# A change to a kernel

A Trainium2 kernel in Tile for eight cores. Each change is traced through the code before it is run; then its result is given, and at the end why.

## The inputs

From the reference program:

~~~python
kernel_name = 'mk_flamingo_gated_d1_seqx_r4_f5d297'
~~~

The reference program's inputs, by name, type and shape, before any split over the cores:

~~~text
x: bfloat16 [4, 512, 512]
ctx_512: bfloat16 [4, 512, 128]
g_xattn: bfloat16 [1]
g_ffn: bfloat16 [1]
L0_xattn_W: bfloat16 [1, 256]
L0_xattn_b: bfloat16 [1]
L0_ffn_w1: bfloat16 [1408, 512]
L0_ffn_w2: bfloat16 [1408, 512]
L0_ffn_w3: bfloat16 [512, 1408]
~~~

## The kernel

This version passes the check below.

~~~python
from concourse import bass, mybir
from concourse.replica_groups import get_cc_xor_peer_info
ACT = mybir.ActivationFunctionType
OP = mybir.AluOpType
AX = mybir.AxisListType
BF = mybir.dt.bfloat16
F32 = mybir.dt.float32
F16 = mybir.dt.float16
I16 = mybir.dt.int16
P = 128
D = 512
H = 1408
NJ = 11
NW = 1408 * 512
MAGIC = 1536.0
def input_shard_spec():
    return {
        "x": (("core_a", "core_b"), "hbm", None),
        "ctx_512": (("core_a", "core_b"), None, None),
    }
def kernel(tc, ins, outs):
    nc = tc.nc
    V, S, G, T, SP = nc.vector, nc.scalar, nc.gpsimd, nc.tensor, nc.sync
    out = outs[0]
    out_rows = out.rearrange("b s d -> (b s) d")
    groups = [list(range(8))]
    units = [(0, 2), (2, 4), (4, 6), (6, 8), (8, 10), (10, 11)]
    cgroups = [(0, 4), (4, 8), (8, 11)]
    from contextlib import ExitStack
    with ExitStack() as es:
        sb = es.enter_context(tc.sbuf_pool(name="sb", bufs=1))
        ps = es.enter_context(tc.psum_pool(name="ps", bufs=1))
        def st(shape, dt, name):
            return sb.tile(shape, dt, name=name)
        xb = st([P, 2, D], BF, "xb")
        xv = ins["x"][0].rearrange("(t p) d -> p t d", p=P)
        SP.dma_start(out=xb[:, 0, :], in_=xv[:, 0, :])
        ctxn = st([P, 4, P], BF, "ctxn")
        S.dma_start(out=ctxn[:], in_=ins["ctx_512"][0].rearrange("(q p) c -> p q c", p=P))
        pid = G.partition_id()
        ctxo = st([P, 2, P], BF, "ctxo")
        G.dma_start(
            out=ctxo[:],
            in_=ins["ctx_512"][0, bass.ds((pid % 2) * 256, 256), :].rearrange("(q p) c -> p q c", p=P),
        )
        wsh = st([P, 3, 704], BF, "wsh")
        for i, nm in enumerate(("L0_ffn_w1", "L0_ffn_w2", "L0_ffn_w3")):
            flat = ins[nm].rearrange("a b -> (a b)")
            G.dma_start(
                out=wsh[:, i, :],
                in_=flat[bass.ds(pid * (NW // 8), NW // 8)].rearrange("(p f) -> p f", p=P),
            )
        wcol = st([P, 2], BF, "wcol")
        S.dma_start(out=wcol[:, 0:1], in_=ins["L0_xattn_W"][0, 0:P].rearrange("(p o) -> p o", o=1))
        S.dma_start(out=wcol[:, 1:2], in_=ins["L0_xattn_W"][0, P : 2 * P].rearrange("(p o) -> p o", o=1))
        gsb = st([P, 3], BF, "gsb")
        for i, nm in enumerate(("g_xattn", "g_ffn", "L0_xattn_b")):
            S.dma_start(out=gsb[:, i : i + 1], in_=ins[nm].rearrange("(a o) -> a o", a=1).partition_broadcast(P))
        SP.dma_start(out=xb[:, 1, :], in_=xv[:, 1, :])
        w1n = st([P, NJ, D], BF, "w1n")
        w2n = st([P, NJ, D], BF, "w2n")
        w3n = st([P, 4, H], BF, "w3n")
        w1v = ins["L0_ffn_w1"].rearrange("(j p) d -> p j d", p=P)
        w2v = ins["L0_ffn_w2"].rearrange("(j p) d -> p j d", p=P)
        w3v = ins["L0_ffn_w3"].rearrange("(c p) h -> p c h", p=P)
        for a, b in cgroups:
            SP.dma_start(out=w1n[:, a:b, :], in_=w1v[:, a:b, :])
            SP.dma_start(out=w2n[:, a:b, :], in_=w2v[:, a:b, :])
        for c in range(0, 4, 2):
            SP.dma_start(out=w3n[:, c : c + 2, :], in_=w3v[:, c : c + 2, :])
        ones = st([P, P], F32, "ones")
        V.memset(ones[:], 1.0)
        nhalf = st([P, 1], F32, "nhalf")
        V.memset(nhalf[:], -0.5)
        idb = st([P, P], BF, "idb")
        onesb = st([P, P], BF, "onesb")
        V.memset(onesb[:], 1.0)
        G.affine_select(idb[:], onesb[:], pattern=[[1, P]], compare_op=OP.is_equal, fill=0.0, base=0, channel_multiplier=-1)
        idh = st([P, P], F16, "idh")
        V.tensor_copy(idh[:], idb[:])
        wsum = st([P, 3], F32, "wsum")
        for i in range(3):
            V.tensor_reduce(wsum[:, i : i + 1], wsh[:, i, :], axis=AX.X, op=OP.add, apply_absolute_value=True)
        pt = ps.tile([P, 512], F32, name="sm", tag="sm")
        T.matmul(pt[0:1, 0:3], ones[:, 0:1], wsum[:], start=True, stop=True)
        part = st([1, 4], F32, "part")
        V.memset(part[:], 0.0)
        V.tensor_copy(part[:, 0:3], pt[0:1, 0:3])
        every = st([1, 8, 4], F32, "every")
        recv = st([P, 14, D], BF, "recv")
        with tc.collective(replica_groups=groups, shared_outs=[every[:]], sems=1) as cc:
            inc = cc.remote_dma_broadcast_einops(every[:], part[:], remote_sem=cc.sems[0], repeat="R p f -> S p R f")
            cc.wait_inc(cc.sems[0], inc, acquire=[every[:]])
        pb = ps.tile([P, 512], F32, name="sm", tag="sm")
        T.matmul(pb[:, 0:32], ones[0:1, :], every[:].rearrange("p r f -> p (r f)"), start=True, stop=True)
        wm = st([P, 4], F32, "wm")
        V.tensor_reduce(wm[:], pb[:, 0:32].rearrange("p (r f) -> p f r", r=8), axis=AX.X, op=OP.add)
        V.tensor_scalar(wm[:], wm[:], 1.0 / NW, 1e-5, op0=OP.mult, op1=OP.max)
        ws = st([P, 4], F32, "ws")
        V.reciprocal(ws[:], wm[:])
        tg = st([P, 2], F32, "tg")
        S.activation(tg[:], gsb[:, 0:2], ACT.Tanh)
        k3 = st([P, 1], F32, "k3")
        V.tensor_scalar(k3[:], tg[:, 0:1], 0.3, None, op0=OP.mult)
        k4 = st([P, 1], F32, "k4")
        V.tensor_scalar(k4[:], tg[:, 0:1], 0.4, None, op0=OP.mult)
        ct = ps.tile([P, 1024], BF, name="tp", tag="tp", bufs=2)
        for q in range(4):
            T.transpose(ct[:, q * P : (q + 1) * P], ctxn[:, q, :], idb[:])
        for q in range(2):
            T.transpose(ct[:, (4 + q) * P : (5 + q) * P], ctxo[:, q, :], idb[:])
        ctT = st([P, 6 * P], BF, "ctT")
        V.tensor_copy(ctT[:], ct[:, 0 : 6 * P])
        wjb = st([P, P], BF, "wjb")
        V.tensor_scalar(wjb[:], onesb[:], wcol[:, 1:2], None, op0=OP.mult)
        sib = st([P, 2], F32, "sib")
        psi = ps.tile([P, 512], F32, name="sm", tag="sm")
        for t in range(2):
            T.matmul(psi[:, t : t + 1], ctT[:, (4 + t) * P : (5 + t) * P], wcol[:, 0:1], start=True, stop=True)
        V.tensor_scalar(sib[:], psi[:, 0:2], gsb[:, 2:3], 0.5, op0=OP.add, op1=OP.mult)
        psj = ps.tile([P, 512], F32, name="o", tag="o")
        T.matmul(psj[:], wjb[:], ctT[:, 0:512], start=True, stop=True)
        th = st([P, 2, D], F32, "th")
        thm = st([P, 2], F32, "thm")
        for t in range(2):
            S.activation(th[:, t, :], psj[:], ACT.Tanh, bias=sib[:, t : t + 1], scale=0.5, accum_out=thm[:, t : t + 1])
        V.tensor_scalar(thm[:], thm[:], 1.0 / D, None, op0=OP.mult)
        c = st([P, 2, D], F32, "c")
        xq = st([P, 2, D], F16, "xq")
        xT = st([P, 2, 4, P], BF, "xT")
        stt = st([P, 2, 6], F32, "stt")
        mv = st([P, 2, 2], F32, "mv")
        rr = st([P, 2], F32, "rr")
        xc = st([P, 2, D], F32, "xc")
        sc_ = st([P, 2, D], F32, "sc_")
        mx = st([P, 2], F32, "mx")
        isx = st([P, 2], F32, "isx")
        ss = st([P, 2], F32, "ss")
        junk = st([P, D], F32, "junk")
        s12 = st([P, 2, 2], F32, "s12")
        fl2 = st([P, 2], F32, "fl2")
        kk = st([P, 2], F32, "kk")
        for t in range(2):
            c1 = slice(t, t + 1)
            V.bn_stats(stt[:, t, :], xb[:, t, :])
            V.bn_aggr(mv[:, t, :], stt[:, t, :])
            V.tensor_scalar(rr[:, c1], mv[:, t, 1:2], 1e-5, None, op0=OP.add)
            G.tensor_tensor(rr[:, c1], rr[:, c1], nhalf[:], op=OP.pow)
            V.tensor_scalar(sc_[:, t, :], th[:, t, :], thm[:, c1], k3[:], op0=OP.subtract, op1=OP.mult)
            V.tensor_scalar(xc[:, t, :], xb[:, t, :], mv[:, t, 0:1], None, op0=OP.subtract)
            V.tensor_scalar(rr[:, c1], rr[:, c1], k4[:], 1.0, op0=OP.mult, op1=OP.add)
            V.scalar_tensor_tensor(c[:, t, :], xc[:, t, :], rr[:, c1], sc_[:, t, :], op0=OP.mult, op1=OP.add)
            V.tensor_reduce(mx[:, c1], c[:, t, :], axis=AX.X, op=OP.max, apply_absolute_value=True)
            V.tensor_scalar(mx[:, c1], mx[:, c1], 3.1622777e-11, 1.0 / 127.0, op0=OP.max, op1=OP.mult)
            V.reciprocal(isx[:, c1], mx[:, c1])
            V.tensor_scalar(xq[:, t, :], c[:, t, :], isx[:, c1], MAGIC, op0=OP.mult, op1=OP.add)
            tp = ps.tile([P, 1024], F16, name="tp", tag="tp", bufs=2)
            for k in range(4):
                T.transpose(tp[:, k * P : (k + 1) * P], xq[:, t, k * P : (k + 1) * P], idh[:])
            V.tensor_scalar(xT[:, t].rearrange("p k m -> p (k m)"), tp[:, 0:512], MAGIC, None, op0=OP.subtract)
            S.activation(junk[:], c[:, t, :], ACT.Square, accum_out=ss[:, c1])
            V.tensor_scalar(ss[:, c1], ss[:, c1], (1.0 + 1e-6) / D, 1e-11, op0=OP.mult, op1=OP.add)
            G.tensor_tensor(ss[:, c1], ss[:, c1], nhalf[:], op=OP.pow)
            V.tensor_scalar(ss[:, c1], ss[:, c1], mx[:, c1], None, op0=OP.mult)
            V.tensor_scalar(s12[:, t, :], wm[:, 0:2], ss[:, c1], None, op0=OP.mult)
            V.reciprocal(fl2[:, c1], s12[:, t, 1:2])
            V.tensor_scalar(fl2[:, c1], fl2[:, c1], 1e-8, None, op0=OP.mult)
            V.tensor_scalar(kk[:, c1], thm[:, c1], 1.0, k3[:], op0=OP.add, op1=OP.mult)
            V.tensor_scalar(kk[:, c1], kk[:, c1], mv[:, t, 0:1], None, op0=OP.add)
        w1T = st([P, NJ, 4, P], BF, "w1T")
        w2T = st([P, NJ, 4, P], BF, "w2T")
        w3T = st([P, NJ, D], BF, "w3T")
        wi = es.enter_context(tc.sbuf_pool(name="wi", bufs=3))
        cnt = [0]
        def quant_unit(tp, n, dst, scale_ap):
            q = wi.tile([P, 1024], I16, name="q", tag="q")
            if cnt[0] % 2 == 0:
                S.activation(q[:, 0:n], tp[:, 0:n], ACT.Copy, scale=scale_ap)
            else:
                V.tensor_scalar(q[:, 0:n], tp[:, 0:n], scale_ap, None, op0=OP.mult)
            cnt[0] += 1
            V.tensor_scalar(dst, q[:, 0:n], 1.0, -1.0, op0=OP.min, op1=OP.max)
        def w12_unit(wn, wT, i, u):
            a, b = u
            tp = ps.tile([P, 1024], BF, name="tp", tag="tp", bufs=2)
            for j in range(a, b):
                for k in range(4):
                    o = ((j - a) * 4 + k) * P
                    T.transpose(tp[:, o : o + P], wn[:, j, k * P : (k + 1) * P], idb[:])
            n = (b - a) * 512
            quant_unit(tp, n, wT[:, a:b].rearrange("p j k m -> p (j k m)"), ws[:, i : i + 1])
        def w3_unit(u):
            a, b = u
            tp = ps.tile([P, 1024], BF, name="tp", tag="tp", bufs=2)
            for j in range(a, b):
                for k in range(4):
                    o = ((j - a) * 4 + k) * P
                    T.transpose(tp[:, o : o + P], w3n[:, k, j * P : (j + 1) * P], idb[:])
            n = (b - a) * 512
            quant_unit(tp, n, w3T[:, a:b].rearrange("p j m -> p (j m)"), ws[:, 2:3])
        av = st([P, 2, H], F32, "av")
        amx = st([P, 2, 3], F32, "amx")
        asq = st([P, 2, 3], F32, "asq")
        junk2 = st([P, 512], F32, "junk2")
        gt = es.enter_context(tc.sbuf_pool(name="gt", bufs=2))
        def stage1(t, gi):
            a, b = cgroups[gi]
            n = (b - a) * P
            pg = ps.tile([P, 512], F32, name="pg", tag="pg", bufs=2)
            pu = ps.tile([P, 512], F32, name="pu", tag="pu", bufs=2)
            for k in range(4):
                T.matmul(pg[:, 0:n], xT[:, t, k, :], w1T[:, a:b, k, :], start=(k == 0), stop=(k == 3))
            for k in range(4):
                T.matmul(pu[:, 0:n], xT[:, t, k, :], w2T[:, a:b, k, :], start=(k == 0), stop=(k == 3))
            gate = gt.tile([P, 512], F32, name="gate", tag="gate")
            S.activation(gate[:, 0:n], pg[:, 0:n], ACT.Silu, scale=s12[:, t, 0:1])
            asl = av[:, t, a * P : b * P]
            V.tensor_tensor(asl, pu[:, 0:n], gate[:, 0:n], op=OP.mult)
            V.tensor_reduce(amx[:, t, gi : gi + 1], asl, axis=AX.X, op=OP.max, apply_absolute_value=True)
            S.activation(junk2[:, 0:n], asl, ACT.Square, accum_out=asq[:, t, gi : gi + 1])
        for gi in range(3):
            for u in units[gi * 2 : gi * 2 + 2]:
                w12_unit(w1n, w1T, 0, u)
                w12_unit(w2n, w2T, 1, u)
            stage1(0, gi)
        for gi in range(3):
            stage1(1, gi)
        for u in units:
            w3_unit(u)
        am = st([P, 2], F32, "am")
        ia = st([P, 2], F32, "ia")
        sa = st([P, 2], F32, "sa")
        yy = st([P, 2], F32, "yy")
        aq = st([P, 2, H], F16, "aq")
        aT = st([P, 2, NJ, P], BF, "aT")
        ob = st([P, 2, D], BF, "ob")
        s22 = st([P, 2], F32, "s22")
        def mid(t):
            c1 = slice(t, t + 1)
            V.tensor_reduce(am[:, c1], amx[:, t, :], axis=AX.X, op=OP.max)
            V.tensor_scalar(am[:, c1], am[:, c1], fl2[:, c1], 1.0 / 127.0, op0=OP.max, op1=OP.mult)
            V.reciprocal(ia[:, c1], am[:, c1])
            for a, b in cgroups:
                sl = slice(a * P, b * P)
                V.tensor_scalar(aq[:, t, sl], av[:, t, sl], ia[:, c1], MAGIC, op0=OP.mult, op1=OP.add)
                tp = ps.tile([P, 1024], F16, name="tp", tag="tp", bufs=2)
                for j in range(a, b):
                    T.transpose(tp[:, (j - a) * P : (j - a + 1) * P], aq[:, t, j * P : (j + 1) * P], idh[:])
                n = (b - a) * P
                V.tensor_scalar(aT[:, t, a:b].rearrange("p j m -> p (j m)"), tp[:, 0:n], MAGIC, None, op0=OP.subtract)
            V.tensor_reduce(sa[:, c1], asq[:, t, :], axis=AX.X, op=OP.add)
            V.tensor_tensor(s22[:, c1], s12[:, t, 1:2], s12[:, t, 1:2], op=OP.mult)
            V.tensor_scalar(sa[:, c1], sa[:, c1], s22[:, c1], 1.0 / H, op0=OP.mult, op1=OP.mult)
            V.tensor_scalar(sa[:, c1], sa[:, c1], 1e-6, None, op0=OP.add)
            G.tensor_tensor(sa[:, c1], sa[:, c1], nhalf[:], op=OP.pow)
            V.tensor_scalar(yy[:, c1], am[:, c1], s12[:, t, 1:2], wm[:, 2:3], op0=OP.mult, op1=OP.mult)
            V.tensor_scalar(yy[:, c1], yy[:, c1], sa[:, c1], tg[:, 1:2], op0=OP.mult, op1=OP.mult)
            G.tensor_scalar(c[:, t, :], c[:, t, :], kk[:, c1], None, op0=OP.add)
        def stage3(t):
            c1 = slice(t, t + 1)
            po = ps.tile([P, 512], F32, name="o", tag="o")
            for j in range(NJ):
                T.matmul(po[:], aT[:, t, j, :], w3T[:, j, :], start=(j == 0), stop=(j == NJ - 1))
            V.scalar_tensor_tensor(ob[:, t, :], po[:], yy[:, c1], c[:, t, :], op0=OP.mult, op1=OP.add)
        mid(0)
        stage3(0)
        mid(1)
        stage3(1)
        with tc.collective(replica_groups=groups, shared_outs=[recv[:]], sems=2) as cc:
            for arm in tc.SwitchCoreId([mybir.EngineType.Pool, mybir.EngineType.SP], n=256):
                me = arm.logical % 8
                if me != 0:
                    peer = get_cc_xor_peer_info(arm.logical, me, node_id_4=arm.node_id_4)
                    for t in range(2):
                        cc.remote_dma(
                            recv[:, t * 7 + me - 1, :], ob[:, t, :], remote_sem=cc.sems[t],
                            pid=peer.peer_pid, routing_id=peer.peer_routing_id, dma_engine_mask=peer.peer_dma_mask,
                        )
                else:
                    cc.wait_entry_barrier(synchronizes=[])
                    total = 0
                    for r in range(1, 8):
                        back = get_cc_xor_peer_info(arm.logical + r, r, node_id_4=arm.node_id_4)
                        total += bin(back.peer_dma_mask).count("1")
                    for t in range(2):
                        SP.dma_start(out=out_rows[t * P : (t + 1) * P, :], in_=ob[:, t, :])
                        cc.wait_inc(cc.sems[t], total, acquire=[recv[:, t * 7 : t * 7 + 7, :]])
                        dst = out_rows.rearrange("(r h p) d -> p r h d", r=8, h=2)
                        SP.dma_start(out=dst[:, 1:8, t, :], in_=recv[:, t * 7 : t * 7 + 7, :])
~~~

## The check

Each version is built for the chip and then run in the instruction-level simulator with its race detector on. The run must end, and the outputs must be finite and agree with the reference within bounds. A version can fail by a data race, a semaphore race, a deadlock, NaN or inf, wrong values, a read of memory that it has not written, or a refusal by the build. The simulator fills memory that was never written with NaN and refuses most reads of bytes that still belong to an earlier tile. Tile gives a tile its slot at its first write; tiles of one tag take their slots in the order in which the code first writes them, while other ready work may be reordered; a deadlock over slots is found when the kernel is built. The race detector takes semaphore waits and drains, with what follows from them, as order. Queue order serves between TensorE's matmuls and transposes, except in the row-tile case below; on another engine it does not order a compute instruction's write after an earlier compute instruction's read, whatever the distance. It also counts as data races, when nothing orders them, two engines on one PSUM bank and 32-partition quadrant, reads included; two matmuls from different row tiles of one tiling mode into one bank and quadrant; and two Pool instructions in which different Q7 cores both read or both write the same 16 partitions, the cores being counted from each operand's start partition. A wait on an engine's compute instruction covers its earlier compute instructions. Most reads of SBUF or PSUM bytes last written under another tensor's name are refused, padding included.

## Change 1, to the kernel above

~~~diff
--- before.py
+++ after.py
@@ -17,6 +17,7 @@
     return {
         "x": (("core_a", "core_b"), "hbm", None),
         "ctx_512": (("core_a", "core_b"), None, None),
+        "L0_ffn_w3": (("core_a", "core_b", "hbm"), None),
     }
 def kernel(tc, ins, outs):
     nc = tc.nc
@@ -32,99 +33,102 @@
         ps = es.enter_context(tc.psum_pool(name="ps", bufs=1))
         def st(shape, dt, name):
             return sb.tile(shape, dt, name=name)
+        def dep(frm, to):
+            tc.add_manual_dep(
+                frm.ins, to.ins.name,
+                mybir.DependencyInfo(mybir.DependencyClass.Sync, mybir.DependencyReason.DATA), reason="order",
+            )
         xb = st([P, 2, D], BF, "xb")
         xv = ins["x"][0].rearrange("(t p) d -> p t d", p=P)
-        SP.dma_start(out=xb[:, 0, :], in_=xv[:, 0, :])
         ctxn = st([P, 4, P], BF, "ctxn")
+        w3n = st([64, H], BF, "w3n")
+        wsh = st([P, 2, 704], BF, "wsh")
+        S.dma_start(out=xb[:, 0, :], in_=xv[:, 0, :])
+        SP.dma_start(out=w3n[:], in_=ins["L0_ffn_w3"][:, :])
         S.dma_start(out=ctxn[:], in_=ins["ctx_512"][0].rearrange("(q p) c -> p q c", p=P))
-        pid = G.partition_id()
-        ctxo = st([P, 2, P], BF, "ctxo")
-        G.dma_start(
-            out=ctxo[:],
-            in_=ins["ctx_512"][0, bass.ds((pid % 2) * 256, 256), :].rearrange("(q p) c -> p q c", p=P),
-        )
-        wsh = st([P, 3, 704], BF, "wsh")
-        for i, nm in enumerate(("L0_ffn_w1", "L0_ffn_w2", "L0_ffn_w3")):
+        pidS = SP.partition_id()
+        for i, nm in enumerate(("L0_ffn_w1", "L0_ffn_w2")):
             flat = ins[nm].rearrange("a b -> (a b)")
-            G.dma_start(
+            SP.dma_start(
                 out=wsh[:, i, :],
-                in_=flat[bass.ds(pid * (NW // 8), NW // 8)].rearrange("(p f) -> p f", p=P),
+                in_=flat[bass.ds(pidS * (NW // 8), NW // 8)].rearrange("(p f) -> p f", p=P),
             )
+        S.dma_start(out=xb[:, 1, :], in_=xv[:, 1, :])
         wcol = st([P, 2], BF, "wcol")
-        S.dma_start(out=wcol[:, 0:1], in_=ins["L0_xattn_W"][0, 0:P].rearrange("(p o) -> p o", o=1))
-        S.dma_start(out=wcol[:, 1:2], in_=ins["L0_xattn_W"][0, P : 2 * P].rearrange("(p o) -> p o", o=1))
+        G.dma_start(out=wcol[:], in_=ins["L0_xattn_W"][0].rearrange("(c p) -> p c", p=P))
         gsb = st([P, 3], BF, "gsb")
-        for i, nm in enumerate(("g_xattn", "g_ffn", "L0_xattn_b")):
-            S.dma_start(out=gsb[:, i : i + 1], in_=ins[nm].rearrange("(a o) -> a o", a=1).partition_broadcast(P))
-        SP.dma_start(out=xb[:, 1, :], in_=xv[:, 1, :])
+        for i, nm in enumerate(("L0_xattn_b", "g_xattn", "g_ffn")):
+            G.dma_start(out=gsb[:, i : i + 1], in_=ins[nm].rearrange("(a o) -> a o", a=1).partition_broadcast(P))
         w1n = st([P, NJ, D], BF, "w1n")
         w2n = st([P, NJ, D], BF, "w2n")
-        w3n = st([P, 4, H], BF, "w3n")
         w1v = ins["L0_ffn_w1"].rearrange("(j p) d -> p j d", p=P)
         w2v = ins["L0_ffn_w2"].rearrange("(j p) d -> p j d", p=P)
-        w3v = ins["L0_ffn_w3"].rearrange("(c p) h -> p c h", p=P)
-        for a, b in cgroups:
-            SP.dma_start(out=w1n[:, a:b, :], in_=w1v[:, a:b, :])
-            SP.dma_start(out=w2n[:, a:b, :], in_=w2v[:, a:b, :])
-        for c in range(0, 4, 2):
-            SP.dma_start(out=w3n[:, c : c + 2, :], in_=w3v[:, c : c + 2, :])
+        chunks = []
+        for a, b in units:
+            for wn, wv in ((w1n, w1v), (w2n, w2v)):
+                d = SP.dma_start(out=wn[:, a:b, :], in_=wv[:, a:b, :])
+                if len(chunks) >= 3:
+                    dep(d, chunks[-3])
+                chunks.append(d)
+        onesb = st([P, 512], BF, "onesb")
+        V.memset(onesb[:], 1.0)
+        idb = st([P, P], BF, "idb")
+        G.affine_select(idb[:], onesb[:, 0:P], pattern=[[1, P]], compare_op=OP.is_equal, fill=0.0, base=0, channel_multiplier=-1)
+        warm = st([P, 2], F32, "warm")
+        S.activation(warm[:, 0:1], onesb[:, 0:1], ACT.Silu)
         ones = st([P, P], F32, "ones")
         V.memset(ones[:], 1.0)
         nhalf = st([P, 1], F32, "nhalf")
         V.memset(nhalf[:], -0.5)
-        idb = st([P, P], BF, "idb")
-        onesb = st([P, P], BF, "onesb")
-        V.memset(onesb[:], 1.0)
-        G.affine_select(idb[:], onesb[:], pattern=[[1, P]], compare_op=OP.is_equal, fill=0.0, base=0, channel_multiplier=-1)
         idh = st([P, P], F16, "idh")
-        V.tensor_copy(idh[:], idb[:])
         wsum = st([P, 3], F32, "wsum")
-        for i in range(3):
-            V.tensor_reduce(wsum[:, i : i + 1], wsh[:, i, :], axis=AX.X, op=OP.add, apply_absolute_value=True)
-        pt = ps.tile([P, 512], F32, name="sm", tag="sm")
-        T.matmul(pt[0:1, 0:3], ones[:, 0:1], wsum[:], start=True, stop=True)
+        V.memset(wsum[:], 0.0)
         part = st([1, 4], F32, "part")
         V.memset(part[:], 0.0)
-        V.tensor_copy(part[:, 0:3], pt[0:1, 0:3])
+        pw = ps.tile([P, 512], F32, name="o", tag="o")
+        for i in range(7):
+            T.matmul(pw[:], onesb[:, 0:P], onesb[:], start=True, stop=True)
+        V.tensor_copy(idh[:], idb[:])
         every = st([1, 8, 4], F32, "every")
+        w3all = st([P, 8, NJ, 64], BF, "w3all")
         recv = st([P, 14, D], BF, "recv")
-        with tc.collective(replica_groups=groups, shared_outs=[every[:]], sems=1) as cc:
-            inc = cc.remote_dma_broadcast_einops(every[:], part[:], remote_sem=cc.sems[0], repeat="R p f -> S p R f")
-            cc.wait_inc(cc.sems[0], inc, acquire=[every[:]])
-        pb = ps.tile([P, 512], F32, name="sm", tag="sm")
-        T.matmul(pb[:, 0:32], ones[0:1, :], every[:].rearrange("p r f -> p (r f)"), start=True, stop=True)
-        wm = st([P, 4], F32, "wm")
-        V.tensor_reduce(wm[:], pb[:, 0:32].rearrange("p (r f) -> p f r", r=8), axis=AX.X, op=OP.add)
-        V.tensor_scalar(wm[:], wm[:], 1.0 / NW, 1e-5, op0=OP.mult, op1=OP.max)
-        ws = st([P, 4], F32, "ws")
-        V.reciprocal(ws[:], wm[:])
+        cc = es.enter_context(
+            tc.collective(replica_groups=groups, shared_outs=[every[:], w3all[:], recv[:]], sems=4)
+        )
+        pidT = T.partition_id()
+        ct = ps.tile([P, 1024], BF, name="tp", tag="tp", bufs=3)
+        for q in range(4):
+            T.transpose(ct[:, q * P : (q + 1) * P], ctxn[:, q, :], idb[:])
+        ctT = st([P, 4 * P], BF, "ctT")
+        V.tensor_copy(ctT[:], ct[:, 0 : 4 * P])
+        wjb = st([P, P], BF, "wjb")
+        V.tensor_scalar(wjb[:], onesb[:, 0:P], wcol[:, 1:2], None, op0=OP.mult)
+        sib = st([P, 2], F32, "sib")
+        psi = ps.tile([P, 512], F32, name="sm", tag="sm")
+        for t in range(2):
+            T.matmul(
+                psi[:, t : t + 1], ctT[:, bass.ds((pidT % 2) * 256 + t * P, P)], wcol[:, 0:1], start=True, stop=True
+            )
+        V.tensor_scalar(sib[:], psi[:, 0:2], gsb[:, 0:1], 0.5, op0=OP.add, op1=OP.mult)
+        psj = ps.tile([P, 512], F32, name="o", tag="o")
+        T.matmul(psj[:], wjb[:], ctT[:], start=True, stop=True)
         tg = st([P, 2], F32, "tg")
-        S.activation(tg[:], gsb[:, 0:2], ACT.Tanh)
+        S.activation(tg[:], gsb[:, 1:3], ACT.Tanh)
         k3 = st([P, 1], F32, "k3")
         V.tensor_scalar(k3[:], tg[:, 0:1], 0.3, None, op0=OP.mult)
         k4 = st([P, 1], F32, "k4")
         V.tensor_scalar(k4[:], tg[:, 0:1], 0.4, None, op0=OP.mult)
-        ct = ps.tile([P, 1024], BF, name="tp", tag="tp", bufs=2)
-        for q in range(4):
-            T.transpose(ct[:, q * P : (q + 1) * P], ctxn[:, q, :], idb[:])
-        for q in range(2):
-            T.transpose(ct[:, (4 + q) * P : (5 + q) * P], ctxo[:, q, :], idb[:])
-        ctT = st([P, 6 * P], BF, "ctT")
-        V.tensor_copy(ctT[:], ct[:, 0 : 6 * P])
-        wjb = st([P, P], BF, "wjb")
-        V.tensor_scalar(wjb[:], onesb[:], wcol[:, 1:2], None, op0=OP.mult)
-        sib = st([P, 2], F32, "sib")
-        psi = ps.tile([P, 512], F32, name="sm", tag="sm")
-        for t in range(2):
-            T.matmul(psi[:, t : t + 1], ctT[:, (4 + t) * P : (5 + t) * P], wcol[:, 0:1], start=True, stop=True)
-        V.tensor_scalar(sib[:], psi[:, 0:2], gsb[:, 2:3], 0.5, op0=OP.add, op1=OP.mult)
-        psj = ps.tile([P, 512], F32, name="o", tag="o")
-        T.matmul(psj[:], wjb[:], ctT[:, 0:512], start=True, stop=True)
         th = st([P, 2, D], F32, "th")
         thm = st([P, 2], F32, "thm")
-        for t in range(2):
-            S.activation(th[:, t, :], psj[:], ACT.Tanh, bias=sib[:, t : t + 1], scale=0.5, accum_out=thm[:, t : t + 1])
-        V.tensor_scalar(thm[:], thm[:], 1.0 / D, None, op0=OP.mult)
+        wjunk = st([64, H], BF, "wjunk")
+        S.activation(wjunk[:], w3n[:], ACT.Abs, accum_out=wsum[0:64, 2:3])
+        for i in range(2):
+            V.tensor_reduce(wsum[:, i : i + 1], wsh[:, i, :], axis=AX.X, op=OP.add, apply_absolute_value=True)
+        pt = ps.tile([P, 512], F32, name="sm", tag="sm")
+        T.matmul(pt[0:1, 0:3], ones[:, 0:1], wsum[:], start=True, stop=True)
+        V.tensor_copy(part[:, 0:3], pt[0:1, 0:3])
+        inc = cc.remote_dma_broadcast_einops(every[:], part[:], remote_sem=cc.sems[0], repeat="R p f -> S p R f")
+        cc.wait_inc(cc.sems[0], inc, acquire=[every[:]])
         c = st([P, 2, D], F32, "c")
         xq = st([P, 2, D], F16, "xq")
         xT = st([P, 2, 4, P], BF, "xT")
@@ -136,68 +140,95 @@
         mx = st([P, 2], F32, "mx")
         isx = st([P, 2], F32, "isx")
         ss = st([P, 2], F32, "ss")
+        nk = st([P, 2], F32, "nk")
         junk = st([P, D], F32, "junk")
         s12 = st([P, 2, 2], F32, "s12")
         fl2 = st([P, 2], F32, "fl2")
         kk = st([P, 2], F32, "kk")
-        for t in range(2):
+        wm = st([P, 4], F32, "wm")
+        ws = st([P, 4], F32, "ws")
+        def stats(t):
             c1 = slice(t, t + 1)
             V.bn_stats(stt[:, t, :], xb[:, t, :])
             V.bn_aggr(mv[:, t, :], stt[:, t, :])
             V.tensor_scalar(rr[:, c1], mv[:, t, 1:2], 1e-5, None, op0=OP.add)
             G.tensor_tensor(rr[:, c1], rr[:, c1], nhalf[:], op=OP.pow)
-            V.tensor_scalar(sc_[:, t, :], th[:, t, :], thm[:, c1], k3[:], op0=OP.subtract, op1=OP.mult)
-            V.tensor_scalar(xc[:, t, :], xb[:, t, :], mv[:, t, 0:1], None, op0=OP.subtract)
             V.tensor_scalar(rr[:, c1], rr[:, c1], k4[:], 1.0, op0=OP.mult, op1=OP.add)
-            V.scalar_tensor_tensor(c[:, t, :], xc[:, t, :], rr[:, c1], sc_[:, t, :], op0=OP.mult, op1=OP.add)
+            V.tensor_scalar(nk[:, c1], mv[:, t, 0:1], -1.0, rr[:, c1], op0=OP.mult, op1=OP.mult)
+            G.tensor_scalar(xc[:, t, :], xb[:, t, :], rr[:, c1], nk[:, c1], op0=OP.mult, op1=OP.add)
+        def xchain(t):
+            c1 = slice(t, t + 1)
+            S.activation(th[:, t, :], psj[:], ACT.Tanh, bias=sib[:, t : t + 1], scale=0.5, accum_out=thm[:, t : t + 1])
+            V.tensor_scalar(thm[:, c1], thm[:, c1], 1.0 / D, k3[:], op0=OP.mult, op1=OP.mult)
+            if t == 0:
+                V.tensor_scalar(sc_[:, t, :], th[:, t, :], k3[:], thm[:, c1], op0=OP.mult, op1=OP.subtract)
+            else:
+                V.tensor_scalar(nk[:, c1], thm[:, c1], -1.0, None, op0=OP.mult)
+                G.tensor_scalar(sc_[:, t, :], th[:, t, :], k3[:], nk[:, c1], op0=OP.mult, op1=OP.add)
+            V.tensor_tensor(c[:, t, :], xc[:, t, :], sc_[:, t, :], op=OP.add)
             V.tensor_reduce(mx[:, c1], c[:, t, :], axis=AX.X, op=OP.max, apply_absolute_value=True)
             V.tensor_scalar(mx[:, c1], mx[:, c1], 3.1622777e-11, 1.0 / 127.0, op0=OP.max, op1=OP.mult)
             V.reciprocal(isx[:, c1], mx[:, c1])
             V.tensor_scalar(xq[:, t, :], c[:, t, :], isx[:, c1], MAGIC, op0=OP.mult, op1=OP.add)
-            tp = ps.tile([P, 1024], F16, name="tp", tag="tp", bufs=2)
+            tp = ps.tile([P, 1024], F16, name="tp", tag="tp", bufs=3)
             for k in range(4):
                 T.transpose(tp[:, k * P : (k + 1) * P], xq[:, t, k * P : (k + 1) * P], idh[:])
             V.tensor_scalar(xT[:, t].rearrange("p k m -> p (k m)"), tp[:, 0:512], MAGIC, None, op0=OP.subtract)
             S.activation(junk[:], c[:, t, :], ACT.Square, accum_out=ss[:, c1])
             V.tensor_scalar(ss[:, c1], ss[:, c1], (1.0 + 1e-6) / D, 1e-11, op0=OP.mult, op1=OP.add)
             G.tensor_tensor(ss[:, c1], ss[:, c1], nhalf[:], op=OP.pow)
-            V.tensor_scalar(ss[:, c1], ss[:, c1], mx[:, c1], None, op0=OP.mult)
-            V.tensor_scalar(s12[:, t, :], wm[:, 0:2], ss[:, c1], None, op0=OP.mult)
+        def xscales(t):
+            c1 = slice(t, t + 1)
+            V.tensor_scalar(s12[:, t, :], wm[:, 0:2], ss[:, c1], mx[:, c1], op0=OP.mult, op1=OP.mult)
             V.reciprocal(fl2[:, c1], s12[:, t, 1:2])
             V.tensor_scalar(fl2[:, c1], fl2[:, c1], 1e-8, None, op0=OP.mult)
-            V.tensor_scalar(kk[:, c1], thm[:, c1], 1.0, k3[:], op0=OP.add, op1=OP.mult)
-            V.tensor_scalar(kk[:, c1], kk[:, c1], mv[:, t, 0:1], None, op0=OP.add)
+            V.tensor_scalar(kk[:, c1], thm[:, c1], k3[:], mv[:, t, 0:1], op0=OP.add, op1=OP.add)
+            G.tensor_scalar(c1k[:, t, :], c[:, t, :], kk[:, c1], 1.0, op0=OP.add, op1=OP.mult)
+        c1k = st([P, 2, D], F32, "c1k")
+        def wmeans():
+            pb = ps.tile([P, 512], F32, name="sm", tag="sm")
+            T.matmul(pb[:, 0:32], ones[0:1, :], every[:].rearrange("p r f -> p (r f)"), start=True, stop=True)
+            V.tensor_reduce(wm[:], pb[:, 0:32].rearrange("p (r f) -> p f r", r=8), axis=AX.X, op=OP.add)
+            V.tensor_scalar(wm[:], wm[:], 1.0 / NW, 1e-5, op0=OP.mult, op1=OP.max)
+            V.reciprocal(ws[:], wm[:])
         w1T = st([P, NJ, 4, P], BF, "w1T")
         w2T = st([P, NJ, 4, P], BF, "w2T")
-        w3T = st([P, NJ, D], BF, "w3T")
-        wi = es.enter_context(tc.sbuf_pool(name="wi", bufs=3))
-        cnt = [0]
-        def quant_unit(tp, n, dst, scale_ap):
+        wi = es.enter_context(tc.sbuf_pool(name="wi", bufs=4))
+        def quant(tp, n, dst, sc, mode):
+            if mode == "raw":
+                S.activation(dst, tp[:, 0:n], ACT.Copy)
+                later.append((n, dst, sc))
+                return
             q = wi.tile([P, 1024], I16, name="q", tag="q")
-            if cnt[0] % 2 == 0:
-                S.activation(q[:, 0:n], tp[:, 0:n], ACT.Copy, scale=scale_ap)
+            if mode == "act":
+                S.activation(q[:, 0:n], tp[:, 0:n], ACT.Copy, scale=sc)
             else:
-                V.tensor_scalar(q[:, 0:n], tp[:, 0:n], scale_ap, None, op0=OP.mult)
-            cnt[0] += 1
+                V.tensor_scalar(q[:, 0:n], tp[:, 0:n], sc, None, op0=OP.mult)
             V.tensor_scalar(dst, q[:, 0:n], 1.0, -1.0, op0=OP.min, op1=OP.max)
-        def w12_unit(wn, wT, i, u):
+        later = []
+        def flush():
+            for n, dst, sc in later:
+                q = wi.tile([P, 1024], I16, name="q", tag="q")
+                V.tensor_scalar(q[:, 0:n], dst, sc, None, op0=OP.mult)
+                V.tensor_scalar(dst, q[:, 0:n], 1.0, -1.0, op0=OP.min, op1=OP.max)
+            later.clear()
+        def w12_unit(wn, wT, i, u, mode):
             a, b = u
-            tp = ps.tile([P, 1024], BF, name="tp", tag="tp", bufs=2)
+            tp = ps.tile([P, 1024], BF, name="tp", tag="tp", bufs=3)
             for j in range(a, b):
                 for k in range(4):
                     o = ((j - a) * 4 + k) * P
                     T.transpose(tp[:, o : o + P], wn[:, j, k * P : (k + 1) * P], idb[:])
             n = (b - a) * 512
-            quant_unit(tp, n, wT[:, a:b].rearrange("p j k m -> p (j k m)"), ws[:, i : i + 1])
-        def w3_unit(u):
-            a, b = u
-            tp = ps.tile([P, 1024], BF, name="tp", tag="tp", bufs=2)
-            for j in range(a, b):
-                for k in range(4):
-                    o = ((j - a) * 4 + k) * P
-                    T.transpose(tp[:, o : o + P], w3n[:, k, j * P : (j + 1) * P], idb[:])
-            n = (b - a) * 512
-            quant_unit(tp, n, w3T[:, a:b].rearrange("p j m -> p (j m)"), ws[:, 2:3])
+            quant(tp, n, wT[:, a:b].rearrange("p j k m -> p (j k m)"), ws[:, i : i + 1], mode)
+        w3q = st([P, NJ, 64], BF, "w3q")
+        def w3_shard():
+            tp = ps.tile([P, 1024], BF, name="tp", tag="tp", bufs=3)
+            for j in range(NJ):
+                T.transpose(tp[:, j * 64 : (j + 1) * 64], w3n[:, j * P : (j + 1) * P], idb[0:64, 0:64])
+            quant(tp, NJ * 64, w3q[:].rearrange("p j m -> p (j m)"), ws[:, 2:3], "raw")
+            flush()
+            return cc.remote_dma_broadcast_einops(w3all[:].rearrange("p r j d -> p r (j d)"), w3q[:].rearrange("p j m -> p (j m)"), remote_sem=cc.sems[1], repeat="R p f -> S p R f")
         av = st([P, 2, H], F32, "av")
         amx = st([P, 2, 3], F32, "amx")
         asq = st([P, 2, 3], F32, "asq")
@@ -206,8 +237,8 @@
         def stage1(t, gi):
             a, b = cgroups[gi]
             n = (b - a) * P
-            pg = ps.tile([P, 512], F32, name="pg", tag="pg", bufs=2)
-            pu = ps.tile([P, 512], F32, name="pu", tag="pu", bufs=2)
+            pg = ps.tile([P, 512], F32, name="pg", tag="pg", bufs=3)
+            pu = ps.tile([P, 512], F32, name="pg", tag="pg", bufs=3)
             for k in range(4):
                 T.matmul(pg[:, 0:n], xT[:, t, k, :], w1T[:, a:b, k, :], start=(k == 0), stop=(k == 3))
             for k in range(4):
@@ -218,15 +249,6 @@
             V.tensor_tensor(asl, pu[:, 0:n], gate[:, 0:n], op=OP.mult)
             V.tensor_reduce(amx[:, t, gi : gi + 1], asl, axis=AX.X, op=OP.max, apply_absolute_value=True)
             S.activation(junk2[:, 0:n], asl, ACT.Square, accum_out=asq[:, t, gi : gi + 1])
-        for gi in range(3):
-            for u in units[gi * 2 : gi * 2 + 2]:
-                w12_unit(w1n, w1T, 0, u)
-                w12_unit(w2n, w2T, 1, u)
-            stage1(0, gi)
-        for gi in range(3):
-            stage1(1, gi)
-        for u in units:
-            w3_unit(u)
         am = st([P, 2], F32, "am")
         ia = st([P, 2], F32, "ia")
         sa = st([P, 2], F32, "sa")
@@ -240,10 +262,11 @@
             V.tensor_reduce(am[:, c1], amx[:, t, :], axis=AX.X, op=OP.max)
             V.tensor_scalar(am[:, c1], am[:, c1], fl2[:, c1], 1.0 / 127.0, op0=OP.max, op1=OP.mult)
             V.reciprocal(ia[:, c1], am[:, c1])
-            for a, b in cgroups:
+            for gi, (a, b) in enumerate(cgroups):
                 sl = slice(a * P, b * P)
-                V.tensor_scalar(aq[:, t, sl], av[:, t, sl], ia[:, c1], MAGIC, op0=OP.mult, op1=OP.add)
-                tp = ps.tile([P, 1024], F16, name="tp", tag="tp", bufs=2)
+                E = G if t == 0 else V
+                E.tensor_scalar(aq[:, t, sl], av[:, t, sl], ia[:, c1], MAGIC, op0=OP.mult, op1=OP.add)
+                tp = ps.tile([P, 1024], F16, name="tp", tag="tp", bufs=3)
                 for j in range(a, b):
                     T.transpose(tp[:, (j - a) * P : (j - a + 1) * P], aq[:, t, j * P : (j + 1) * P], idh[:])
                 n = (b - a) * P
@@ -255,35 +278,66 @@
             G.tensor_tensor(sa[:, c1], sa[:, c1], nhalf[:], op=OP.pow)
             V.tensor_scalar(yy[:, c1], am[:, c1], s12[:, t, 1:2], wm[:, 2:3], op0=OP.mult, op1=OP.mult)
             V.tensor_scalar(yy[:, c1], yy[:, c1], sa[:, c1], tg[:, 1:2], op0=OP.mult, op1=OP.mult)
-            G.tensor_scalar(c[:, t, :], c[:, t, :], kk[:, c1], None, op0=OP.add)
         def stage3(t):
             c1 = slice(t, t + 1)
             po = ps.tile([P, 512], F32, name="o", tag="o")
             for j in range(NJ):
-                T.matmul(po[:], aT[:, t, j, :], w3T[:, j, :], start=(j == 0), stop=(j == NJ - 1))
-            V.scalar_tensor_tensor(ob[:, t, :], po[:], yy[:, c1], c[:, t, :], op0=OP.mult, op1=OP.add)
-        mid(0)
-        stage3(0)
-        mid(1)
-        stage3(1)
-        with tc.collective(replica_groups=groups, shared_outs=[recv[:]], sems=2) as cc:
+                T.matmul(
+                    po[:].rearrange("p (r d) -> p r d", r=8), aT[:, t, j, :], w3all[:, :, j, :],
+                    start=(j == 0), stop=(j == NJ - 1),
+                )
+            V.scalar_tensor_tensor(ob[:, t, :], po[:], yy[:, c1], c1k[:, t, :], op0=OP.mult, op1=OP.add)
+        def gather(t):
             for arm in tc.SwitchCoreId([mybir.EngineType.Pool, mybir.EngineType.SP], n=256):
                 me = arm.logical % 8
+                sl = recv[:, t * 7 : t * 7 + 7, :]
                 if me != 0:
                     peer = get_cc_xor_peer_info(arm.logical, me, node_id_4=arm.node_id_4)
-                    for t in range(2):
-                        cc.remote_dma(
-                            recv[:, t * 7 + me - 1, :], ob[:, t, :], remote_sem=cc.sems[t],
-                            pid=peer.peer_pid, routing_id=peer.peer_routing_id, dma_engine_mask=peer.peer_dma_mask,
-                        )
+                    cc.remote_dma(
+                        recv[:, t * 7 + me - 1, :], ob[:, t, :], remote_sem=cc.sems[2 + t],
+                        pid=peer.peer_pid, routing_id=peer.peer_routing_id, dma_engine_mask=peer.peer_dma_mask,
+                    )
                 else:
                     cc.wait_entry_barrier(synchronizes=[])
                     total = 0
                     for r in range(1, 8):
                         back = get_cc_xor_peer_info(arm.logical + r, r, node_id_4=arm.node_id_4)
                         total += bin(back.peer_dma_mask).count("1")
-                    for t in range(2):
-                        SP.dma_start(out=out_rows[t * P : (t + 1) * P, :], in_=ob[:, t, :])
-                        cc.wait_inc(cc.sems[t], total, acquire=[recv[:, t * 7 : t * 7 + 7, :]])
-                        dst = out_rows.rearrange("(r h p) d -> p r h d", r=8, h=2)
-                        SP.dma_start(out=dst[:, 1:8, t, :], in_=recv[:, t * 7 : t * 7 + 7, :])
+                    SP.dma_start(out=out_rows[t * P : (t + 1) * P, :], in_=ob[:, t, :])
+                    cc.wait_inc(cc.sems[2 + t], total, acquire=[sl])
+                    dst = out_rows.rearrange("(r h p) d -> p r h d", r=8, h=2)
+                    SP.dma_start(out=dst[:, 1:8, t, :], in_=sl)
+        stats(0)
+        stats(1)
+        w12_unit(w1n, w1T, 0, units[0], "raw")
+        w12_unit(w2n, w2T, 1, units[0], "raw")
+        xchain(0)
+        w12_unit(w1n, w1T, 0, units[1], "raw")
+        wmeans()
+        flush()
+        xscales(0)
+        w12_unit(w2n, w2T, 1, units[1], "act")
+        stage1(0, 0)
+        inc3 = w3_shard()
+        cc.wait_inc(cc.sems[1], inc3, acquire=[w3all[:]])
+        xchain(1)
+        xscales(1)
+        w12_unit(w1n, w1T, 0, units[2], "act")
+        w12_unit(w2n, w2T, 1, units[2], "dve")
+        w12_unit(w1n, w1T, 0, units[3], "act")
+        w12_unit(w2n, w2T, 1, units[3], "act")
+        stage1(0, 1)
+        w12_unit(w1n, w1T, 0, units[4], "act")
+        w12_unit(w2n, w2T, 1, units[4], "dve")
+        w12_unit(w1n, w1T, 0, units[5], "act")
+        w12_unit(w2n, w2T, 1, units[5], "act")
+        stage1(0, 2)
+        mid(0)
+        stage1(1, 0)
+        stage1(1, 1)
+        stage1(1, 2)
+        stage3(0)
+        gather(0)
+        mid(1)
+        stage3(1)
+        gather(1)
~~~

### Trace

1. The hunks in order, what each touches:
 - Spec: `L0_ffn_w3` becomes sharded over all eight cores on dim 0.
 - Loads: `w3n` is `[64, H]`, `wsh` loses its third plane, `ctxo` goes, queues move between SP, S and G, and `dep` edges chain the w1/w2 chunks.
 - Setup: `onesb` is 512 wide, a `warm` Silu and seven `pw` matmuls are added, and `wsum` is cleared.
 - Collectives: one `cc` with four semaphores replaces two contexts; `w3all` is shared.
 - Context: the own half is picked by a register offset on `ctT`.
 - x chain: split into `stats`, `xchain` and `xscales`; some work moves to G; `c1k` is new.
 - Weights: raw/act/dve modes, `flush`, `w3_shard`.
 - `pg` and `pu` share a tag of three; `tp` has three.
 - Stage 3 reads `w3all`; `gather(t)` is called twice.

2. Does w3 sharding keep the order? The output view `(r h p) d` puts the sequence half as the least significant part of r, and the old code used `pid % 2` for it, matching core_a, core_b, hbm. Core r holds rows 64r to 64r+63. `w3n` is 64 × 1408 = 90112 elements, which is NW/8, so its absolute sum is a proper share. `accum_out=wsum[0:64, 2:3]` fills partitions 0-63, and `V.memset(wsum[:], 0.0)` supplies zeros for 64-127 before `T.matmul(pt[0:1, 0:3], ...)`. `part[:, 3]` comes from its memset. No byte of the sum is unwritten.

3. w3 shapes. For j = 0, 5 and 10 the transpose writes `tp` columns 0:64, 320:384 and 640:704, from `[64, 128]` with `idb[0:64, 0:64]`. That is 1408 of the bank's 2048 bytes. The runs are even and unit step, so the Trainium skill's PSUM page, on paired two-byte transpose writes, gives each element its own address. `w3all[:, :, j, :]` is `[128, 8, 64]`, 512 columns, and column r*64+d is output feature r*64+d. The accumulation over 11 j values starts only at j = 0. The values agree with the old `w3T`.

4. PSUM space and slots. `tp` takes 3 banks, `pg` 3, `o` 1, `sm` 1: eight in all, the full memory. `o` is first written as `pw`, `psj`, `po(0)`, `po(1)`. `psj` is last read by `xchain(1)`, which the code places before `stage3(0)`; `pw` has no reader and frees after its matmuls. `sm` goes `psi`, `pt`, `pb`, each read before the next. `pg` has three slots: stage1(0,0) takes two, stage1(0,1) takes the third and one that stage1(0,0) has freed, and stage1(0,2) takes freed ones. Each is read by the Silu or the multiply of its own stage, so no holder waits on a later taker.

5. `tp` order against the network. Does a `tp` holder need something behind it? `ct`, the two raw units, x chain 0 and a third raw unit need no weight mean; raw evacuation is `S.activation(dst, tp[:, 0:n], ACT.Copy)`. The first unit that needs `ws` follows `wmeans()`, and `wmeans` needs `every`, sent earlier from `part`, which needs `sm` and, for `psi` ahead of it there, `ct`. `w3_shard` precedes `xchain(1)`, so a Pool wait on `sems[1]` has its own send ahead of it in code order. `mid(0)` depends only on stage1(0,·). No cycle appears.

6. `wi` has four slots. The first `flush` takes three `q` tiles, then the w3 flush and later units take more; each is freed by the clamp that follows. The raw path stores bf16 weights unchanged as bf16, then scales to int16 and clamps in place, equal to the old path. The units run: 0 both raw, 1 raw and act, 2 to 5 act or dve, so `w1T[:, 0:11]` and `w2T[:, 0:11]` are complete group by group.

7. Arithmetic of the x chain. `nk = -mean*rr`, `xc = x*rr + nk`, which is (x-mean)*rr. `thm` becomes mean*k3, and `sc_` is th*k3 - thm in both branches. `kk = thm + k3 + mean` equals the old (m+1)*k3 + mean since `thm` already carries k3. `s12 = wm*ss*mx` as before. `nk[:, 1]` is rewritten by V after G read it in `stats(1)`; queue order would not cover this, but the language's dependency tracking sees the same tile and puts in the wait. `gsb` is now b, g_xattn, g_ffn, and readers use 0, 1:3, so `tg` keeps its meaning.

8. Register offset on TensorE: `ctT[:, bass.ds((pidT % 2) * 256 + t * P, P)]` reaches at most 256+128+128 = 512, the width of `ctT`. The bf16 start is element aligned. Two `start=True` matmuls share the bank but nothing accumulates, so cleared bits do no harm.

9. New operands on G: `xc`, `sc_`, `aq`, `c1k` read and write SBUF only; no PSUM operand reaches G. All start at partition 0, so each Q7 core stays on its own 16 partitions. `aq` on G multiplies and adds MAGIC in fp32, then stores fp16 in 1409 to 1663, where the step is 1, as on V. `c1k` is bound before `xscales` is called.

10. `wcol` from `rearrange("(c p) -> p c", p=P)` has a last step of 128 elements. The DMA page says a strided last dim lowers to one descriptor per element: 256 descriptors, slow and legal. Whether a builder check objects to such a pattern is not in the printed lines.

11. `dep(d, chunks[-3])`: from the fourth chunk on, each names the one three before it. An edge of either direction always joins index i to i-3, so the edges alone close no cycle; the natural reading makes SP wait for an earlier DMA's completion, which it can meet.

12. Semaphores: `sems[0]` for `every`, `sems[1]` for `w3all`, `sems[2]` and `sems[3]` for the gathers. Each has one wait, on its full total, and no increment serves two waits. No compute instruction writes the destinations `w3all` and `recv`, so a peer's early arrival overwrites nothing. `cc.wait_entry_barrier(synchronizes=[])` now runs twice on core 0, after broadcasts in the same collective; its inner handling is unseen. Core 0 waiting in `gather(0)` needs peers' `ob[:, 0, :]`, which need only broadcasts that core 0 already sent.

13. Weighing. No data race, unwritten read, slot cycle or changed value was found. The remaining doubts are builder checks: the second entry barrier and the strided `wcol` load. The riskiest new access is the stage 3 read of `w3all`, filled by eight cores; `cc.wait_inc(cc.sems[1], inc3, acquire=[w3all[:]])` closes it. The forecast is a pass.

Verdict before the run: it passes the check (chance of passing: 71 in 100).

### Result

The version passed the check.

## Why change 1 passed

A near version read memory that it had not written, or went out of bounds:

~~~text
concourse.bass_interp.WorkerFailure: Worker process crashed during simulation: 1 (exit code 1), 2 (exit code 1), 3 (exit code 1), 4 (exit code 1), 5 (exit code 1), 6 (exit code 1), 7 (exit code 1), 8 (exit code 1)
Worker 1 raised RuntimeError: Attempt to read data for sbuf tensor ws_214 (id: 51) accessed memory that's uninitialized
(The other workers' errors are in this exception's `raised`, and on stderr.)
~~~

From that version to this one (the hunks that bear on the fault; 2 others are left out):

~~~diff
--- before.py
+++ after.py
@@ -178,4 +178,6 @@
             V.tensor_scalar(ss[:, c1], ss[:, c1], (1.0 + 1e-6) / D, 1e-11, op0=OP.mult, op1=OP.add)
             G.tensor_tensor(ss[:, c1], ss[:, c1], nhalf[:], op=OP.pow)
+        def xscales(t):
+            c1 = slice(t, t + 1)
             V.tensor_scalar(s12[:, t, :], wm[:, 0:2], ss[:, c1], mx[:, c1], op0=OP.mult, op1=OP.mult)
             V.reciprocal(fl2[:, c1], s12[:, t, 1:2])
@@ -194,13 +196,21 @@
         wi = es.enter_context(tc.sbuf_pool(name="wi", bufs=4))
         def quant(tp, n, dst, sc, mode):
-            q = wi.tile([P, 1024], I16, name="q", tag="q")
             if mode == "raw":
                 S.activation(dst, tp[:, 0:n], ACT.Copy)
-                V.tensor_scalar(q[:, 0:n], dst, sc, None, op0=OP.mult)
-            elif mode == "act":
+                later.append((n, dst, sc))
+                return
+            q = wi.tile([P, 1024], I16, name="q", tag="q")
+            if mode == "act":
                 S.activation(q[:, 0:n], tp[:, 0:n], ACT.Copy, scale=sc)
             else:
                 V.tensor_scalar(q[:, 0:n], tp[:, 0:n], sc, None, op0=OP.mult)
             V.tensor_scalar(dst, q[:, 0:n], 1.0, -1.0, op0=OP.min, op1=OP.max)
+        later = []
+        def flush():
+            for n, dst, sc in later:
+                q = wi.tile([P, 1024], I16, name="q", tag="q")
+                V.tensor_scalar(q[:, 0:n], dst, sc, None, op0=OP.mult)
+                V.tensor_scalar(dst, q[:, 0:n], 1.0, -1.0, op0=OP.min, op1=OP.max)
+            later.clear()
         def w12_unit(wn, wT, i, u, mode):
             a, b = u
@@ -304,4 +315,6 @@
         w12_unit(w1n, w1T, 0, units[1], "raw")
         wmeans()
+        flush()
+        xscales(0)
         w12_unit(w2n, w2T, 1, units[1], "act")
         stage1(0, 0)
~~~

The place most easily broken is the order in which the code writes and reads `ws` and `wm`. The raw units now come ahead of `wmeans()`, which alone writes both tiles: `V.tensor_scalar(wm[:], wm[:], 1.0 / NW, ...)` and `V.reciprocal(ws[:], wm[:])`.

In the near version the raw branch scaled at once with `V.tensor_scalar(q[:, 0:n], dst, sc, None, op0=OP.mult)`. `sc` is a slice of `ws`, so `w12_unit(w1n, w1T, 0, units[0], "raw")` read it before any line wrote it. Its run stopped with `sbuf tensor ws_214 ... accessed memory that's uninitialized`. The deciding rule is the check's: most reads of unwritten memory are refused, this one by `V.tensor_scalar` included. Tile orders accesses as the code gives them and makes no earlier reader wait for a later writer.

Here `later.append((n, dst, sc))` and `return` leave only the unscaled copy. `flush()` directly after `wmeans()` scales the three stored pieces, and `w3_shard` flushes its own.

The split `xscales` does the same for `wm`. In the near version `xchain(0)` held `s12[:, t, :], wm[:, 0:2]` ahead of `wmeans()`, a second early read that the message does not name. Now `xscales(0)` follows `wmeans()`. The pass settles nothing about the chip.

The trace in hindsight. The forecast was right. Step 5 decided it: "The first unit that needs `ws` follows `wmeans()`". It asked that about slots, though, and no step traced `wm` into `xscales(0)`; step 13 instead ranked `w3all` riskiest.

Two statements in step 5 are false. "a Pool wait on `sems[1]`": `cc.wait_inc` here, without `block_collective=True`, executes nothing and holds no engine; later accesses of `w3all` wait. "`mid(0)` depends only on stage1(0,·)": it also reads `fl2`, `s12`, `wm`, `tg` and `nhalf`, all written earlier.

The pass settles the doubts over the strided `wcol` load, the repeated entry barrier and the `dep` edges, for this check. Step 11 took the edge direction by "natural reading", and step 12 left the barrier's handling unseen.

To carry over. When work is moved ahead of a value that arrives by a collective, list every read of the tiles derived from it, helper arguments such as `sc` included, and confirm that each is called after the code that writes them.
